# A change to a kernel

A Trainium2 kernel in Tile. Each change is traced through the code before it is run; then its result is given, and at the end why.

## The inputs

From the reference program:

~~~python
kernel_name = 'mk_gnn_preln_d2_gnn_r8_118a41'
~~~

The reference program's inputs, by name, type and shape:

~~~text
x: float32 [12500, 128]
src: int32 [200000]
dst: int32 [200000]
edge_attr_50: float32 [200000, 50]
L0_gnn_W_rel: float32 [128, 128]
L0_gnn_W_root: float32 [128, 128]
L0_gnn_b_rel: float32 [128]
L1_gnn_We1: float32 [50, 128]
L1_gnn_be1: float32 [128]
L1_gnn_We2: float32 [128, 128]
L1_gnn_be2: float32 [128]
L1_gnn_Wn1: float32 [128, 128]
L1_gnn_bn1: float32 [128]
L1_gnn_Wn2: float32 [128, 128]
L1_gnn_bn2: float32 [128]
~~~

## The kernel

This version passes the check below.

~~~python
from contextlib import ExitStack, nullcontext
import concourse.bass as bass
import concourse.tile as tile
from concourse import mybir
from concourse.bass import ds
from concourse.masks import make_identity
from concourse._compat import with_exitstack
F32 = mybir.dt.float32
I32 = mybir.dt.int32
AF = mybir.ActivationFunctionType
ALU = mybir.AluOpType
AX = mybir.AxisListType
PSUM = bass.MemoryType.PSUM
DRAM = bass.MemoryType.DRAM
P = 128
D = 128
GT = 8
GE = GT * P
W = 128
WG = 512
GL = 4
NB = 4
EPS = 1e-5
@with_exitstack
def kernel_body(
    ctx: ExitStack,
    tc: tile.TileContext,
    n_edges: int,
    x: bass.AP,
    src_t: bass.AP,
    dst_t: bass.AP,
    ef_t: bass.AP,
    w_rel_t: bass.AP,
    w_root_t: bass.AP,
    b_rel: bass.AP,
    we1: bass.AP,
    be1: bass.AP,
    we2: bass.AP,
    be2: bass.AP,
    wn1: bass.AP,
    bn1: bass.AP,
    wn2: bass.AP,
    bn2: bass.AP,
    out: bass.AP,
):
    nc = tc.nc
    N = x.shape[0]
    EF = ef_t.shape[0]
    NT = src_t.shape[1]
    NG = NT // GT
    NW = -(-N // WG)
    assert NG <= 512 and N + W <= NW * WG
    batches = []
    n0 = 0
    while n0 < N:
        nt = min(NB, (N - n0) // P)
        rows = P if nt else N - n0
        nt = max(nt, 1)
        batches.append((n0, rows, nt))
        n0 += rows * nt
    const = ctx.enter_context(tc.tile_pool(name="const", bufs=1))
    state = ctx.enter_context(tc.tile_pool(name="state", bufs=1))
    dram = ctx.enter_context(tc.tile_pool(name="dram", bufs=1, space=DRAM))
    h0_d = dram.tile([N, D], F32, name="h0_d")
    h1_d = dram.tile([N, D], F32, name="h1_d")
    agg = state.tile([P, NW * WG], F32, name="agg")
    keep = state.tile([P, -(-N // P), D], F32, name="keep")
    src_sb = const.tile([P, NT], I32, name="src_sb")
    nc.sync.dma_start(out=src_sb, in_=src_t)
    def load(ap, name):
        t = const.tile(list(ap.shape), F32, name=name)
        nc.scalar.dma_start(out=t, in_=ap)
        return t
    w_root_sb = load(w_root_t, "w_root_sb")
    w_rel_sb = load(w_rel_t, "w_rel_sb")
    we1_sb, we2_sb = load(we1, "we1_sb"), load(we2, "we2_sb")
    wn1_sb, wn2_sb = load(wn1, "wn1_sb"), load(wn2, "wn2_sb")
    be1_sb, bn1_sb = load(be1, "be1_sb"), load(bn1, "bn1_sb")
    def load_rows(ap, name):
        t = const.tile([P, D], F32, name=name)
        nc.scalar.dma_start(out=t, in_=ap.to_broadcast([P, D]))
        return t
    b_rel_sb = load_rows(b_rel, "b_rel_sb")
    be2_sb = load_rows(be2, "be2_sb")
    bn2_sb = load_rows(bn2, "bn2_sb")
    ident = const.tile([P, P], F32, name="ident")
    make_identity(nc, ident)
    eps = const.tile([P, 1], F32, name="eps")
    nc.vector.memset(eps, EPS)
    ones_c = const.tile([P, 1], F32, name="ones_c")
    nc.vector.memset(ones_c, 1.0)
    ones_r = const.tile([1, P], F32, name="ones_r")
    nc.vector.memset(ones_r, 1.0)
    iota = const.tile([P, WG], F32, name="iota")
    nc.gpsimd.iota(
        iota, pattern=[[1, WG]], base=0, channel_multiplier=0,
        allow_small_or_imprecise_dtypes=True,
    )
    nc.vector.memset(agg, 0.0)
    base_i = const.tile([1, NG], I32, name="base_i")
    rel = const.tile([P, NG, GT], F32, name="rel")
    rest = const.tile([P, NG, GT], F32, name="rest")
    n_rest = const.tile([1, NG], I32, name="n_rest")
    any_rest = const.tile([1, 1], I32, name="any_rest")
    with (
        tc.tile_pool(name="setup", bufs=1) as sp,
        tc.tile_pool(name="setup_ps", bufs=1, space=PSUM) as pp,
    ):
        dst_i = sp.tile([P, NG, GT], I32, name="dst_i")
        nc.sync.dma_start(out=dst_i, in_=dst_t.rearrange("p (g t) -> p g t", t=GT))
        dst_f = sp.tile([P, NG, GT], F32, name="dst_f")
        nc.vector.tensor_copy(dst_f, dst_i)
        nc.vector.tensor_copy(base_i, dst_i[0:1, :, 0])
        base_f = sp.tile([1, NG], F32, name="base_f")
        nc.vector.tensor_copy(base_f, dst_i[0:1, :, 0])
        base_ps = pp.tile([P, NG], F32, name="base_ps")
        nc.tensor.matmul(base_ps, ones_r, base_f, start=True, stop=True)
        base_b = sp.tile([P, NG], F32, name="base_b")
        nc.vector.tensor_copy(base_b, base_ps)
        nc.vector.tensor_sub(rel, dst_f, base_b.unsqueeze(2).to_broadcast([P, NG, GT]))
        inside = sp.tile([P, NG, GT], F32, name="inside")
        nc.vector.tensor_scalar(inside, rel, 0.0, None, op0=ALU.is_ge)
        nc.vector.scalar_tensor_tensor(inside, rel, float(W), inside, op0=ALU.is_lt, op1=ALU.mult)
        gone = sp.tile([P, NG, GT], F32, name="gone")
        nc.vector.scalar_tensor_tensor(gone, dst_f, 1.0, inside, op0=ALU.add, op1=ALU.mult)
        nc.vector.tensor_sub(rest, dst_f, gone)
        left = sp.tile([P, NG, GT], F32, name="left")
        nc.vector.tensor_scalar(left, rest, 0.0, None, op0=ALU.is_ge)
        count = sp.tile([P, NG], F32, name="count")
        nc.vector.tensor_reduce(count, left, AX.X, ALU.add)
        count_ps = pp.tile([1, NG], F32, name="count_ps")
        nc.tensor.matmul(count_ps, ones_c, count, start=True, stop=True)
        nc.vector.tensor_copy(n_rest, count_ps)
        total = sp.tile([1, 1], F32, name="total")
        nc.vector.tensor_reduce(total, count_ps, AX.X, ALU.add)
        nc.vector.tensor_copy(any_rest, total)
    def norm_relu(pool, xt, rows, nt):
        st = pool.tile([P, NB, 6], F32, name="st")
        mv = pool.tile([P, NB, 2], F32, name="mv")
        for t in range(nt):
            nc.vector.bn_stats(st[:rows, t, :], xt[:rows, t, :])
            nc.vector.bn_aggr(mv[:rows, t, :], st[:rows, t, :])
        sd = pool.tile([P, NB], F32, name="sd")
        nc.scalar.activation(sd[:rows, :nt], mv[:rows, :nt, 1], AF.Sqrt, bias=eps[:rows])
        rs = pool.tile([P, NB], F32, name="rs")
        nc.vector.reciprocal(rs[:rows, :nt], sd[:rows, :nt])
        nm = pool.tile([P, NB], F32, name="nm")
        nc.vector.scalar_tensor_tensor(
            nm[:rows, :nt], mv[:rows, :nt, 0], -1.0, rs[:rows, :nt], op0=ALU.mult, op1=ALU.mult
        )
        h = pool.tile([P, NB, D], F32, name="h")
        for t in range(nt):
            nc.scalar.activation(
                h[:rows, t, :], xt[:rows, t, :], AF.Relu,
                bias=nm[:rows, t : t + 1], scale=rs[:rows, t : t + 1],
            )
        return h
    def rows_of(ap, n0, rows, nt):
        return ap[n0 : n0 + rows * nt, :].rearrange("(t p) d -> p t d", p=rows)
    def all_rows(t, rows, nt):
        return t.unsqueeze(1).to_broadcast([P, NB, D])[:rows, :nt, :]
    with (
        tc.tile_pool(name="n0", bufs=3) as np_,
        tc.tile_pool(name="n0_ps", bufs=2, space=PSUM) as pp,
    ):
        for n0, rows, nt in batches:
            t0 = n0 // P
            xt = np_.tile([P, NB, D], F32, name="xt")
            nc.sync.dma_start(out=xt[:rows, :nt, :], in_=rows_of(x, n0, rows, nt))
            h = norm_relu(np_, xt, rows, nt)
            nc.scalar.dma_start(out=rows_of(h0_d, n0, rows, nt), in_=h[:rows, :nt, :])
            tp = pp.tile([P, NB, P], F32, name="tp")
            for t in range(nt):
                nc.tensor.transpose(tp[:, t, :rows], h[:rows, t, :], ident[:rows, :rows])
            hT = np_.tile([P, NB, P], F32, name="hT")
            nc.scalar.copy(hT[:, :nt, :rows], tp[:, :nt, :rows])
            rp = pp.tile([P, NB, D], F32, name="rp")
            for t in range(nt):
                nc.tensor.matmul(rp[:rows, t, :], hT[:, t, :rows], w_root_sb, start=True, stop=True)
            nc.vector.tensor_add(
                xt[:rows, :nt, :], xt[:rows, :nt, :], all_rows(b_rel_sb, rows, nt)
            )
            nc.vector.tensor_add(
                keep[:rows, t0 : t0 + nt, :], rp[:rows, :nt, :], xt[:rows, :nt, :]
            )
    def gather(hs, h_d, idx, tiles):
        for t in range(tiles):
            nc.gpsimd.indirect_dma_start(
                out=hs[:, t, :], out_offset=None, in_=h_d,
                in_offset=bass.IndirectOffsetOnAxis(ap=idx[:, t : t + 1], axis=0),
            )
    def weigh(pool, pp, hs, ef, tiles):
        msg = pool.tile([P, GT, D], F32, name="msg")
        for c in range(0, tiles, NB):
            n = min(NB, tiles - c)
            hp = pp.tile([P, NB * P], F32, name="hp")
            nc.tensor.matmul(
                hp[:, : n * P], we1_sb, ef[:, c * P : (c + n) * P], start=True, stop=True
            )
            hid = pool.tile([P, NB * P], F32, name="hid")
            nc.scalar.activation(hid[:, : n * P], hp[:, : n * P], AF.Silu, bias=be1_sb)
            wp = pp.tile([P, NB, D], F32, name="wp")
            for t in range(n):
                nc.tensor.matmul(
                    wp[:, t, :], hid[:, t * P : (t + 1) * P], we2_sb, start=True, stop=True
                )
            nc.vector.tensor_add(msg[:, c : c + n, :], wp[:, :n, :], all_rows(be2_sb, P, n))
            nc.vector.tensor_mul(
                msg[:, c : c + n, :], msg[:, c : c + n, :], hs[:, c : c + n, :]
            )
        return msg
    def edges(h_d, weighted, tag):
        with (
            tc.tile_pool(name=f"e{tag}", bufs=3) as ep,
            tc.tile_pool(name=f"e{tag}_ps", bufs=2, space=PSUM) as pp,
        ):
            added = {}
            for g in range(NG):
                if g % GL == 0:
                    with tc.issue_after(added[g - GL]) if g else nullcontext():
                        _, firsts = nc.values_load_multi_w_load_instructions(
                            base_i[0:1, g : min(g + GL, NG)],
                            engines=[mybir.EngineType.DVE], min_val=0, max_val=N - 1,
                        )
                tiles = min(GT, -(-(n_edges - g * GE) // P))
                hs = ep.tile([P, GT, D], F32, name="hs", bufs=4)
                gather(hs, h_d, src_sb[:, g * GT : (g + 1) * GT], tiles)
                if weighted:
                    ef = ep.tile([EF, GE], F32, name="ef")
                    nc.sync.dma_start(
                        out=ef[:, : tiles * P], in_=ef_t[:, g * GE : g * GE + tiles * P]
                    )
                oh = ep.tile([P, GT, W], F32, name="oh", bufs=2)
                nc.vector.tensor_tensor(
                    oh[:, :tiles, :],
                    iota[:, :W].unsqueeze(1).to_broadcast([P, tiles, W]),
                    rel[:, g, :tiles].unsqueeze(2).to_broadcast([P, tiles, W]),
                    ALU.is_equal,
                )
                msg = weigh(ep, pp, hs, ef, tiles) if weighted else hs
                ap = pp.tile([P, W], F32, name="ap")
                for t in range(tiles):
                    nc.tensor.matmul(
                        ap, msg[:, t, :], oh[:, t, :], start=(t == 0), stop=(t == tiles - 1)
                    )
                window = agg[:, ds(firsts[g % GL], W)]
                added[g] = nc.vector.tensor_add(window, window, ap).ins
        with (
            tc.tile_pool(name=f"r{tag}", bufs=1) as ep,
            tc.tile_pool(name=f"r{tag}_ps", bufs=2, space=PSUM) as pp,
        ):
            some = nc.values_load(any_rest[0:1, 0:1], min_val=0, max_val=NT * P)
            with tc.If(some > 0):
                with tc.For_i(0, NG, 1) as g:
                    n = nc.values_load(n_rest[0:1, ds(g, 1)], min_val=0, max_val=GE)
                    with tc.If(n > 0):
                        idx = ep.tile([P, GT], I32, name="idx")
                        nc.sync.dma_start(out=idx, in_=src_t[:, ds(g * GT, GT)])
                        far = ep.tile([P, GT], F32, name="far")
                        nc.vector.tensor_copy(
                            far, rest.rearrange("p g t -> p (g t)")[:, ds(g * GT, GT)]
                        )
                        hs = ep.tile([P, GT, D], F32, name="hs")
                        gather(hs, h_d, idx, GT)
                        msg = hs
                        if weighted:
                            ef = ep.tile([EF, GE], F32, name="ef")
                            nc.sync.dma_start(out=ef, in_=ef_t[:, ds(g * GE, GE)])
                            msg = weigh(ep, pp, hs, ef, GT)
                        for w in range(NW):
                            off = ep.tile([P, GT], F32, name="off", bufs=2)
                            nc.vector.tensor_scalar_add(off, far, float(-w * WG))
                            oh = ep.tile([P, GT, WG], F32, name="oh")
                            nc.vector.tensor_tensor(
                                oh,
                                iota.unsqueeze(1).to_broadcast([P, GT, WG]),
                                off.unsqueeze(2).to_broadcast([P, GT, WG]),
                                ALU.is_equal,
                            )
                            ap = pp.tile([P, WG], F32, name="ap")
                            for t in range(GT):
                                nc.tensor.matmul(
                                    ap, msg[:, t, :], oh[:, t, :],
                                    start=(t == 0), stop=(t == GT - 1),
                                )
                            nc.vector.tensor_add(
                                agg[:, w * WG : (w + 1) * WG], agg[:, w * WG : (w + 1) * WG], ap
                            )
    edges(h0_d, False, 0)
    with (
        tc.tile_pool(name="n1", bufs=3) as np_,
        tc.tile_pool(name="n1_ps", bufs=2, space=PSUM) as pp,
    ):
        for n0, rows, nt in batches:
            t0 = n0 // P
            op = pp.tile([P, NB, D], F32, name="op")
            for t in range(nt):
                s = n0 + t * rows
                nc.tensor.matmul(op[:rows, t, :], agg[:, s : s + rows], w_rel_sb, start=True, stop=True)
            kt = keep[:rows, t0 : t0 + nt, :]
            nc.vector.tensor_add(kt, op[:rows, :nt, :], kt)
            h = norm_relu(np_, keep[:, t0 : t0 + nt, :], rows, nt)
            nc.sync.dma_start(out=rows_of(h1_d, n0, rows, nt), in_=h[:rows, :nt, :])
            nc.vector.tensor_add(kt, kt, h[:rows, :nt, :])
            nc.vector.tensor_add(kt, kt, all_rows(bn2_sb, rows, nt))
            nc.vector.memset(agg[:, n0 : n0 + rows * nt], 0.0)
    edges(h1_d, True, 1)
    with (
        tc.tile_pool(name="n2", bufs=3) as np_,
        tc.tile_pool(name="n2_ps", bufs=2, space=PSUM) as pp,
    ):
        for n0, rows, nt in batches:
            t0, m = n0 // P, rows * nt
            hp = pp.tile([P, NB * P], F32, name="hp")
            nc.tensor.matmul(hp[:, :m], wn1_sb, agg[:, n0 : n0 + m], start=True, stop=True)
            hid = np_.tile([P, NB * P], F32, name="hid")
            nc.scalar.activation(hid[:, :m], hp[:, :m], AF.Silu, bias=bn1_sb)
            op = pp.tile([P, NB, D], F32, name="op")
            for t in range(nt):
                nc.tensor.matmul(
                    op[:rows, t, :], hid[:, t * rows : (t + 1) * rows], wn2_sb, start=True, stop=True
                )
            ot = np_.tile([P, NB, D], F32, name="ot")
            nc.vector.tensor_add(
                ot[:rows, :nt, :], op[:rows, :nt, :], keep[:rows, t0 : t0 + nt, :]
            )
            nc.sync.dma_start(out=rows_of(out, n0, rows, nt), in_=ot[:rows, :nt, :])
def kernel(**inputs):
    import numpy as np
    import concourse.bacc as bacc
    from concourse.bass_utils import run_bass_kernel_spmd
    a = {k: np.asarray(v) for k, v in inputs.items()}
    n_edges = a["src"].shape[0]
    pad = -n_edges % GE
    def by_tile(v, fill):
        return np.pad(v, (0, pad), constant_values=fill).reshape(-1, P).T
    arrays = {
        "x": a["x"],
        "src_t": by_tile(a["src"], 0),
        "dst_t": by_tile(a["dst"], -1),
        "ef_t": np.pad(a["edge_attr_50"].T, ((0, 0), (0, pad))),
        "w_rel_t": a["L0_gnn_W_rel"].T,
        "w_root_t": a["L0_gnn_W_root"].T,
        "b_rel": a["L0_gnn_b_rel"].reshape(1, -1),
        "we1": a["L1_gnn_We1"],
        "be1": a["L1_gnn_be1"].reshape(-1, 1),
        "we2": a["L1_gnn_We2"],
        "be2": a["L1_gnn_be2"].reshape(1, -1),
        "wn1": a["L1_gnn_Wn1"],
        "bn1": a["L1_gnn_bn1"].reshape(-1, 1),
        "wn2": a["L1_gnn_Wn2"],
        "bn2": a["L1_gnn_bn2"].reshape(1, -1),
    }
    arrays = {f"in_{k}": np.ascontiguousarray(v) for k, v in arrays.items()}
    nc = bacc.Bacc("TRN2", target_bir_lowering=False, num_devices=1)
    args = [
        nc.dram_tensor(k, v.shape, mybir.dt.from_np(v.dtype), kind="ExternalInput").ap()
        for k, v in arrays.items()
    ]
    args.append(nc.dram_tensor("out_x", a["x"].shape, F32, kind="ExternalOutput").ap())
    with tile.TileContext(nc) as tc:
        kernel_body(tc, n_edges, *args)
    r = run_bass_kernel_spmd(nc, [arrays], core_ids=[0])
    return r.results[0]["out_x"]
~~~

## The check

Each version is built for the chip and then run in the instruction-level simulator with its race detector on. The run must end, and the outputs must be finite and agree with the reference within bounds. A version can fail by a data race, a semaphore race, a deadlock, NaN or inf, wrong values, a read of memory that it has not written, or a refusal by the build. The simulator fills memory that was never written with NaN and refuses most reads of bytes that still belong to an earlier tile. Tile gives a tile its slot at its first write; tiles of one tag take their slots in the order in which the code first writes them, while other ready work may be reordered; a deadlock over slots is found when the kernel is built. The race detector takes semaphore waits and drains, with what follows from them, as order. Queue order serves between TensorE's matmuls and transposes, except in the row-tile case below; on another engine it does not order a compute instruction's write after an earlier compute instruction's read, whatever the distance. It also counts as data races, when nothing orders them, two engines on one PSUM bank and 32-partition quadrant, reads included; two matmuls from different row tiles of one tiling mode into one bank and quadrant; and two Pool instructions in which different Q7 cores both read or both write the same 16 partitions, the cores being counted from each operand's start partition. A wait on an engine's compute instruction covers its earlier compute instructions. Most reads of SBUF or PSUM bytes last written under another tensor's name are refused, padding included.

## Change 1, to the kernel above

~~~diff
--- before.py
+++ after.py
@@ -1,4 +1,4 @@
-from contextlib import ExitStack, nullcontext
+from contextlib import ExitStack
 import concourse.bass as bass
 import concourse.tile as tile
 from concourse import mybir
@@ -20,6 +20,11 @@
 WG = 512
 GL = 4
 NB = 4
+HB = 6
+OB = 3
+EB = 2
+AB = 2
+WB = 3
 EPS = 1e-5
 @with_exitstack
 def kernel_body(
@@ -209,42 +214,166 @@
                 msg[:, c : c + n, :], msg[:, c : c + n, :], hs[:, c : c + n, :]
             )
         return msg
+    SEM = {k: tc.alloc_semaphore(f"s_{k}") for k in ("pe_hp", "pe_wp", "pe_ap", "act", "oh", "msg", "add")}
+    for i in range(HB):
+        for c in range(2):
+            SEM[f"hs{i}_{c}"] = tc.alloc_semaphore(f"s_hs{i}_{c}")
+    for i in range(EB):
+        SEM[f"ef{i}"] = tc.alloc_semaphore(f"s_ef{i}")
+    count = {k: 0 for k in SEM}
+    seen = {}
+    def at(engine, *needs):
+        for sem, n in needs:
+            if n > seen.get((engine, sem), 0):
+                seen[engine, sem] = n
+                engine.wait_ge(SEM[sem], n)
+    def inc(ins, sem, by=1):
+        ins.then_inc(SEM[sem], by)
+        count[sem] += by
+        return count[sem]
     def edges(h_d, weighted, tag):
+        halves = [(g, c) for g in range(NG) for c in range(2)]
+        tiles_of = {
+            (g, c): max(0, min(NB, -(-(n_edges - g * GE) // P) - c * NB)) for g, c in halves
+        }
+        halves = [k for k in halves if tiles_of[k]]
+        last = {g: c for g, c in halves}
         with (
-            tc.tile_pool(name=f"e{tag}", bufs=3) as ep,
-            tc.tile_pool(name=f"e{tag}_ps", bufs=2, space=PSUM) as pp,
+            tc.tile_pool(name=f"e{tag}", bufs=1) as ep,
+            tc.tile_pool(name=f"e{tag}_ps", bufs=1, space=PSUM) as pp,
         ):
-            added = {}
-            for g in range(NG):
-                if g % GL == 0:
-                    with tc.issue_after(added[g - GL]) if g else nullcontext():
-                        _, firsts = nc.values_load_multi_w_load_instructions(
-                            base_i[0:1, g : min(g + GL, NG)],
-                            engines=[mybir.EngineType.DVE], min_val=0, max_val=N - 1,
-                        )
-                tiles = min(GT, -(-(n_edges - g * GE) // P))
-                hs = ep.tile([P, GT, D], F32, name="hs", bufs=4)
-                gather(hs, h_d, src_sb[:, g * GT : (g + 1) * GT], tiles)
-                if weighted:
-                    ef = ep.tile([EF, GE], F32, name="ef")
-                    nc.sync.dma_start(
-                        out=ef[:, : tiles * P], in_=ef_t[:, g * GE : g * GE + tiles * P]
+            hs = [ep.tile([P, GT, D], F32, name=f"hs{i}") for i in range(HB)]
+            oh = [ep.tile([P, GT, W], F32, name=f"oh{i}") for i in range(OB)]
+            io = pp.tile([P, W], F32, name="io")
+            nc.vector.tensor_copy(io, iota[:, :W])
+            ap = [pp.tile([P, W], F32, name=f"ap{i}") for i in range(AB)]
+            if weighted:
+                ef = [ep.tile([EF, GE], F32, name=f"ef{i}") for i in range(EB)]
+                hid = [ep.tile([P, NB * P], F32, name=f"hid{i}") for i in range(2)]
+                hp = [pp.tile([P, NB * P], F32, name=f"hp{i}") for i in range(2)]
+                wp = [pp.tile([P, NB, D], F32, name=f"wp{i}") for i in range(WB)]
+            done = {}
+            def fetch(g):
+                for t in range(GT):
+                    c = t // NB
+                    if t - c * NB >= tiles_of.get((g, c), 0):
+                        continue
+                    if t == 0:
+                        at(nc.gpsimd, *(done["ap", g - HB],) if g >= HB else ())
+                    ins = nc.gpsimd.indirect_dma_start(
+                        out=hs[g % HB][:, t, :], out_offset=None, in_=h_d,
+                        in_offset=bass.IndirectOffsetOnAxis(
+                            ap=src_sb[:, g * GT + t : g * GT + t + 1], axis=0
+                        ),
                     )
-                oh = ep.tile([P, GT, W], F32, name="oh", bufs=2)
-                nc.vector.tensor_tensor(
-                    oh[:, :tiles, :],
-                    iota[:, :W].unsqueeze(1).to_broadcast([P, tiles, W]),
-                    rel[:, g, :tiles].unsqueeze(2).to_broadcast([P, tiles, W]),
+                    sem = f"hs{g % HB}_{c}"
+                    done["hs", g, c] = sem, inc(ins, sem, 16)
+            def load(g):
+                n = sum(tiles_of.get((g, c), 0) for c in range(2)) * P
+                if g >= EB:
+                    at(nc.sync, done["hp", g - EB, last[g - EB]])
+                ins = nc.sync.dma_start(out=ef[g % EB][:, :n], in_=ef_t[:, g * GE : g * GE + n])
+                done["ef", g] = f"ef{g % EB}", inc(ins, f"ef{g % EB}", 16)
+            def compare(g):
+                n = sum(tiles_of.get((g, c), 0) for c in range(2))
+                if g >= OB:
+                    at(nc.vector, done["ap", g - OB])
+                ins = nc.vector.tensor_tensor(
+                    oh[g % OB][:, :n, :],
+                    io.unsqueeze(1).to_broadcast([P, n, W]),
+                    rel[:, g, :n].unsqueeze(2).to_broadcast([P, n, W]),
                     ALU.is_equal,
                 )
-                msg = weigh(ep, pp, hs, ef, tiles) if weighted else hs
-                ap = pp.tile([P, W], F32, name="ap")
-                for t in range(tiles):
-                    nc.tensor.matmul(
-                        ap, msg[:, t, :], oh[:, t, :], start=(t == 0), stop=(t == tiles - 1)
+                done["oh", g] = "oh", inc(ins, "oh")
+            def hidden(i):
+                g, c = halves[i]
+                n = tiles_of[g, c] * P
+                at(nc.tensor, done["ef", g])
+                if i >= 2:
+                    at(nc.tensor, done["hid", i - 2])
+                ins = nc.tensor.matmul(
+                    hp[i % 2][:, :n], we1_sb, ef[g % EB][:, c * NB * P : c * NB * P + n],
+                    start=True, stop=True,
+                )
+                done["hp", g, c] = "pe_hp", inc(ins, "pe_hp")
+                if c == last[g] and g + EB < NG:
+                    load(g + EB)
+                at(nc.scalar, done["hp", g, c])
+                if i >= 2:
+                    at(nc.scalar, done["wp", i - 2])
+                ins = nc.scalar.activation(hid[i % 2][:, :n], hp[i % 2][:, :n], AF.Silu, bias=be1_sb)
+                done["hid", i] = "act", inc(ins, "act")
+            def weigh_half(i):
+                g, c = halves[i]
+                n = tiles_of[g, c]
+                at(nc.tensor, done["hid", i])
+                if i >= WB:
+                    at(nc.tensor, done["msg", i - WB])
+                for t in range(n):
+                    ins = nc.tensor.matmul(
+                        wp[i % WB][:, t, :], hid[i % 2][:, t * P : (t + 1) * P], we2_sb,
+                        start=True, stop=True,
                     )
-                window = agg[:, ds(firsts[g % GL], W)]
-                added[g] = nc.vector.tensor_add(window, window, ap).ins
+                done["wp", i] = "pe_wp", inc(ins, "pe_wp")
+                at(nc.vector, done["wp", i])
+                w = wp[i % WB][:, :n, :]
+                h = hs[g % HB][:, c * NB : c * NB + n, :]
+                ins = nc.vector.tensor_add(w, w, all_rows(be2_sb, P, n))
+                at(nc.vector, done["hs", g, c], ("msg", inc(ins, "msg")))
+                ins = nc.vector.tensor_mul(h, w, h)
+                done["msg", i] = "msg", inc(ins, "msg")
+            def scatter(i):
+                g, c = halves[i]
+                at(nc.tensor, done["msg", i] if weighted else done["hs", g, c])
+                if c == 0:
+                    at(nc.tensor, done["oh", g])
+                    if g >= AB:
+                        at(nc.tensor, done["add", g - AB])
+                for t in range(tiles_of[g, c]):
+                    ins = nc.tensor.matmul(
+                        ap[g % AB], hs[g % HB][:, c * NB + t, :], oh[g % OB][:, c * NB + t, :],
+                        start=(c == 0 and t == 0), stop=(c == last[g] and t == tiles_of[g, c] - 1),
+                    )
+                if c == last[g]:
+                    done["ap", g] = "pe_ap", inc(ins, "pe_ap")
+            firsts = {}
+            def add(g):
+                if g % GL == 0:
+                    _, firsts[g // GL] = nc.values_load_multi_w_load_instructions(
+                        base_i[0:1, g : min(g + GL, NG)],
+                        engines=[mybir.EngineType.DVE], min_val=0, max_val=N - 1,
+                    )
+                at(nc.vector, done["ap", g])
+                if g:
+                    at(nc.vector, done["add", g - 1])
+                window = agg[:, ds(firsts[g // GL][g % GL], W)]
+                ins = nc.vector.tensor_add(window, window, ap[g % AB])
+                done["add", g] = "add", inc(ins, "add")
+            with tc.tile_critical():
+                for g in range(min(HB, NG)):
+                    fetch(g)
+                for g in range(min(OB - 1, NG)):
+                    compare(g)
+                if weighted:
+                    for g in range(min(EB, NG)):
+                        load(g)
+                    for i in range(min(3, len(halves))):
+                        hidden(i)
+                        if i < 2:
+                            weigh_half(i)
+                for i, (g, c) in enumerate(halves):
+                    if c == 0 and g + OB - 1 < NG:
+                        compare(g + OB - 1)
+                    if c == last[g] and g:
+                        add(g - 1)
+                    if weighted and i + 3 < len(halves):
+                        hidden(i + 3)
+                    if weighted and i + 2 < len(halves):
+                        weigh_half(i + 2)
+                    scatter(i)
+                    if c == last[g] and g + HB < NG:
+                        fetch(g + HB)
+                add(NG - 1)
         with (
             tc.tile_pool(name=f"r{tag}", bufs=1) as ep,
             tc.tile_pool(name=f"r{tag}_ps", bufs=2, space=PSUM) as pp,
~~~

### Trace

1. Inventory of the diff.
- Import: `nullcontext` is dropped.
- Constants: HB=6, OB=3, EB=2, AB=2, WB=3.
- Semaphores: 7 named ones, 12 `hs{i}_{c}` and 2 `ef{i}`, so 21. Helpers `at` and `inc`; the dict `count` reuses the name of a setup tile.
- `edges`: both pools have bufs=1, with tiles hs0..5, oh0..2, io, ap0..1; weighted adds ef0..1, hid0..1, hp0..1, wp0..2.
- `fetch`, `load`, `compare`, `hidden`, `weigh_half`, `scatter` and `add` are traced inside one `tile_critical`. The Tile loop, `issue_after` and the separate msg tile go from the main pass. The rest pass is unchanged.

2. Names and Python. `nullcontext` had one use, which is removed. The tile `count` is last read in setup, before `count = {k: 0 ...}`, and `inc` finds the dict. In `at(nc.gpsimd, *(done["ap", g - HB],) if g >= HB else ())` the star covers the whole conditional, giving one (sem, n) pair or none. `gather` and `weigh` still serve the rest pass.

3. Space. Per-partition SBUF, weighted: hs 6×4096 = 24576, oh 12288, ef 8192, hid 4096, together 49152 bytes. The old pool held hs 16384, oh 8192, ef 12288, msg 12288, hid 6144, together 55296. It shrinks. PSUM weighted: io 1, ap 2, hp 2, wp 3 = 8 banks. wp is 4×128×4 = 2048 bytes and hp 2048 bytes, one bank each. Setup and n1 PSUM pools are closed by then, and `r1_ps` opens after this pool closes. The fit is exact.

4. Operand legality. `compare` reads io (PSUM) and rel (SBUF) and writes SBUF. `tensor_add(w, w, be2)` has one PSUM input and an fp32 PSUM output; `tensor_mul(h, w, h)` has one PSUM input. The Trainium skill's PSUM page allows VectorE one PSUM tensor input and 4-byte writes, so all three stand. ACT and PE operands keep their old memories. All operands start at partition 0.

5. Gather slots. Do the four DMAs on one semaphore let a partial count pass? Group 0 half 0 gives 4×16 = 64 on `hs0_0`, and the wait is for 64, the full total. Group 6 is issued only after `done["ap", 0]`. PE's scatter of group 0 waited for both hs0_0 and hs0_1 (directly, or through msg) before raising pe_ap. So increments 65..128 cannot arrive before the first wait is met. A short last group skips absent tiles in both the DMAs and the total. The gather overwriting hs0 also follows the reads of all its matmuls, and in the weighted pass the in-place mul behind them.

6. oh slots. Before the loop: compare(0), compare(1). At group 0: compare(2), no wait. At group 1: compare(3) overwrites oh0 and waits pe_ap for group 0, traced just before. Middle, g=10: compare(12) waits ap 9, same slot 0. PE takes `done["oh", g]` at c=0, which covers c=1. Near the end `g + OB - 1 < NG` stops it. Every group is compared once.

7. ap banks. Scatter of group 2 writes ap0 after `done["add", 0]`. add(0) is traced in iteration (1, last), ahead of group 2. The DVE add of group g-1 reads the other bank than the one scatter g fills. Start is only at c=0,t=0; between the halves PE writes only hp and wp, which are other banks, so no clear hits the open group. If the final group has only half 0, then last=0 and stop, increment and add all follow it. `add(NG - 1)` closes the run.

8. hp and hid. hidden(2) writes hp0 after act reaches hid 0; ACT writes hid0 after pe_wp for half 0, so PE has read it. The preamble order hidden 0, weigh 0, hidden 1, weigh 1, hidden 2 makes both keys exist. Loop i=0: hidden(3) needs hid 1 and wp 1, both present. i=1: hidden(4) is group 2 and needs ef 2; load(2) came from hidden(1). Is ef0 overwritten early? SP waits pe_hp for (0, last), and PE's order covers half 0. Its semaphore goes to 32 only after PE had waited for 16.

9. wp banks. weigh_half(3) writes wp0 after msg of half 0. The DVE add of be2 then the mul: does the mul read stale PSUM? The DRAIN does not protect a same-engine read after a write, but `at(nc.vector, done["hs", g, c], ("msg", inc(ins, "msg")))` attaches an increment to the add and waits for it. Msg values run add 1, mul 2, add 3, mul 4; `done["msg", i]` takes the even one, so scatter and the bank's reuse follow the mul. PE and DVE never meet in a wp bank.

10. agg windows. Adjacent windows can overlap. `done["add", g - 1]` is waited before each add, so read-modify-write is ordered. Registers: add(4) loads firsts 4..7 after add(3) on the same in-order DVE stream, replacing the removed `issue_after` constraint. base_i was written in setup and is not changed. A window ends by N-1+W, inside the asserted NW*WG.

11. Cycle test. Iteration (g,1): DVE waits ap g-1, whose matmuls precede this iteration's PE work. DVE msg for i+2 needs wp i+2, PE work of this iteration ahead of scatter(i); that PE work needs hid i+2 and msg i-1, both traced earlier. hs for half i+2 belongs to group g+1, fetched at latest after group g-5. Every wait points to an instruction traced earlier, so trace order itself is a valid order.

12. Two passes. Counts and `seen` carry over together, so pass 1 waits for larger totals. Pass 1 starts hs, oh, ap and io with no manual wait. Its gathers read h1_d, which depends on agg from pass 0, and its tiles take slots through the Tile context, which orders the block against earlier accessors. How the block's entry and exit are synchronised on each engine, and whether a loop's semaphore reset touches these semaphores, is not in the printed lines. The io copy sits outside the block and is tracked in the same way.

13. Row tiles. `hidden` contracts over EF rows and the others over 128, but all stationary operands start at partition 0, so no bank mixes row tiles within the block.

14. Weighing. No uncovered pair, cycle, illegal operand or overflow was found. The riskiest new access is the in-place add and mul on wp beside the re-gather of hs; the msg wait and `done["ap", g - HB]` close it. What remains is the behaviour of the multi-engine critical block at its edges. The forecast is that it will pass.

Verdict before the run: it passes the check (chance of passing: 79 in 100).

### Result

The version passed the check. It also gave the right result on a Trainium2 chip.

## Why change 1 passed

A near version failed with a data race:

~~~text
RaceCondition: Single-core race (core 0)
READ(agg_65) without proper synchronization with prior op WRITE(agg_65) which is DVE instruction #324, but this READ is only synchronized with DVE instructions through #321.
Prior Instruction I-1361 : DVE TensorTensor out=[dt.float32@agg_65_set:R[DVE_tmp_29224][[12800, 128], [1, 128]]] in=[dt.float32@agg_65_set:R[DVE_tmp_29224][[12800, 128], [1, 128]], dt.float32@ap0_1129_set:[[128, 128], [1, 128]]] op=AluOpType.add  update:S[s_add]++1
[cut]
~~~

From that version to this one:

~~~diff
--- before.py
+++ after.py
@@ -319,6 +319,6 @@
                 w = wp[i % WB][:, :n, :]
                 h = hs[g % HB][:, c * NB : c * NB + n, :]
-                nc.vector.tensor_add(w, w, all_rows(be2_sb, P, n))
-                at(nc.vector, done["hs", g, c])
+                ins = nc.vector.tensor_add(w, w, all_rows(be2_sb, P, n))
+                at(nc.vector, done["hs", g, c], ("msg", inc(ins, "msg")))
                 ins = nc.vector.tensor_mul(h, w, h)
                 done["msg", i] = "msg", inc(ins, "msg")
@@ -345,4 +345,6 @@
                     )
                 at(nc.vector, done["ap", g])
+                if g:
+                    at(nc.vector, done["add", g - 1])
                 window = agg[:, ds(firsts[g // GL][g % GL], W)]
                 ins = nc.vector.tensor_add(window, window, ap[g % AB])
~~~

The weak point is consecutive `window` adds. In `add(g)`, the target `agg[:, ds(firsts[g // GL][g % GL], W)]` has a register-held start, so two 128-column windows may overlap, and where they do an add reads what the last one wrote. Inside `tile_critical` the ordering is written by hand. `if g: at(nc.vector, done["add", g - 1])` makes DVE wait for the earlier add's own increment.

The near version lacked that wait. Its message names a READ of `agg_65` against the WRITE by DVE #324 (I-1361, a window add with `S[s_add]++1`), synchronised only through #321. `done["ap", g]` proves PE finished, not the previous DVE add. The reading instruction is cut off; likely it is the next window add.

The near version also lacked the wait between `tensor_add(w, w, ...)` and `tensor_mul(h, w, h)`; no message shown names that pair. The passing version waits on `"msg"` there.

The deciding rule is the check's: the race detector takes semaphore waits and drains, with what follows from them, as order; the Trainium skill's VectorE page also says that DRAIN does not make a same-engine read after a write safe, and that a semaphore does. The checker's message agrees. This version passed on the chip; the near version's behaviour there is not run.

The trace in hindsight. The forecast was right. Step 10 decided it: overlapping windows, closed by `done["add", g - 1]`, the same line the near version lacked. Step 9 closed the second same-engine chain on wp with the msg wait. Step 14 ranked the wp pair and the hs re-gather as riskiest, while the message names `agg_65`; both lines had been traced.

Recounted and holding: 21 semaphores, 49152 against 55296 bytes, 8 PSUM banks, 64 on `hs0_0`, msg values 1 to 4, hs reuse after group g-5. 

Step 12 rested on lines not printed, the synchronisation at the critical block's edges and the semaphore reset of loops. The result shows no fault at the edges for this input. Whether the rest branch ran is not shown, so it does not settle the reset.

To carry over. When a loop moves into a critical section with hand-placed semaphores, check each VectorE instruction that reads what an earlier VectorE instruction wrote, including windows with register-held offsets that may overlap, for a wait on that writer's own increment or on that of a later VectorE compute instruction, or for an explicit drain; here a wait on the matmul that feeds it does not cover the add just before it.
